# A change to a kernel

A Trainium2 kernel in raw Bass. Each change is traced through the code before it is run; then its result is given, and at the end why.

## The inputs

From the reference program:

~~~python
kernel_name = 'mk_gnn_ffn_d2_gnn_r8_2711c7'
~~~

The reference program's inputs, by name, type and shape:

~~~text
x: float32 [12500, 256]
src: int32 [212500]
dst: int32 [212500]
L0_gnn_W: float32 [256, 256]
L0_gnn_att_src: float32 [4, 64]
L0_gnn_att_dst: float32 [4, 64]
L0_gnn_bias: float32 [256]
L0_ffn_Wr: float32 [256, 8]
L0_ffn_br: float32 [8]
L0_ffn_W1: float32 [8, 256, 256]
L0_ffn_b1: float32 [8, 256]
L0_ffn_g1: float32 [8, 256]
L0_ffn_be1: float32 [8, 256]
L0_ffn_m1: float32 [8, 256]
L0_ffn_v1: float32 [8, 256]
L0_ffn_W2: float32 [8, 256, 256]
L0_ffn_b2: float32 [8, 256]
L0_ffn_g2: float32 [8, 256]
L0_ffn_be2: float32 [8, 256]
L0_ffn_m2: float32 [8, 256]
L0_ffn_v2: float32 [8, 256]
L0_ffn_Wo: float32 [8, 256, 256]
L0_ffn_bo: float32 [8, 256]
L1_gnn_W: float32 [256, 256]
L1_gnn_att_src: float32 [8, 32]
L1_gnn_att_dst: float32 [8, 32]
L1_gnn_bias: float32 [256]
L1_gnn_gamma: float32 [256]
L1_gnn_beta: float32 [256]
L1_ffn_W_gat: float32 [256, 16]
L1_ffn_att_src: float32 [4, 4]
L1_ffn_att_dst: float32 [4, 4]
L1_ffn_b_gat: float32 [16]
L1_ffn_ln_gamma: float32 [16]
L1_ffn_ln_beta: float32 [16]
L1_ffn_W1: float32 [4, 256, 512]
L1_ffn_b1: float32 [4, 512]
L1_ffn_W2: float32 [4, 512, 256]
L1_ffn_b2: float32 [4, 256]
L1_ffn_edge_index: int32 [2, 131072]
~~~

## The kernel

This version passes the check below. Parts that the changes do not touch are left out, as marked.

~~~python
from contextlib import ExitStack
import concourse.bass as bass
from concourse import mybir
ALU = mybir.AluOpType
ACT = mybir.ActivationFunctionType
AX = mybir.AxisListType
F32 = mybir.dt.float32
I32 = mybir.dt.int32
P = 128
NODES, DIM = 12500, 256
NB = -(-NODES // P)
CHUNK = 4
NCH = -(-NB // CHUNK)
ROWS = NCH * CHUNK * P
LAST = NB - (NCH - 1) * CHUNK
KC = DIM // P
# ... lines 17 to 26 left out
HALF = 8
BODY = 2 * HALF
# ... lines 29 to 35 stand in the diff
        self.nc, self.stage, self.stack, self.sems = nc, stage, ExitStack(), []
    def __enter__(self):
# ... lines 38 to 45 left out
    def sb(self, name, shape, dt=F32):
        return self.stack.enter_context(self.nc.sbuf_tensor(f"{self.stage}_{name}", list(shape), dt))
    def ps(self, name, shape, dt=F32):
        return self.stack.enter_context(self.nc.psum_tensor(f"{self.stage}_{name}", list(shape), dt))
    def sem(self, name):
        self.sems.append(self.nc.alloc_semaphore(f"{self.stage}_{name}"))
        return self.sems[-1]
class Link:
    def __init__(self, eng, sem, base=0):
        self.eng, self.sem, self.base, self.n = eng, sem, base, 0
    def on(self, eng):
        self.eng = eng
        return self
    def __call__(self, ins):
        self.n += 1
        ins.then_inc(self.sem, 1)
        self.eng.wait_ge(self.sem, self.base + self.n)
def make_constants(nc, c):
    K = {
        "ident": c.sb("ident", [P, P]), "ones": c.sb("ones", [P, P]),
        "iota": c.sb("iota", [P, P]), "iotai": c.sb("iotai", [P, P], I32),
        "low": c.sb("low", [P, 1]), "eps": c.sb("eps", [P, 1]), "bneps": c.sb("bneps", [P, 1]),
    }
# ... lines 69 to 86 left out
def sort_keys(nc, K, name, src, dst, keys, tag, own, tables):
    M = keys[0].shape[1]
    LB, PB = M.bit_length() - 1, P.bit_length() - 1
    E = src.shape[0]
    full = E // P
    rest = E - full * P
    edges = full + (rest > 0)
# ... lines 94 to 107 left out
        loaded, numbered, made, stepped, turned, moved = (
            c.sem(n) for n in ("loaded", "numbered", "made", "stepped", "turned", "moved"))
# ... lines 110 to 228 left out
class FirstTables:
    SLOTS, LOT, STORES = 7, 8, 4
    def __init__(self, nc, K, name, xin, ws, table, copies):
        self.nc, self.K, self.name, self.ws, self.copies = nc, K, name, ws, copies
        self.xv, self.tv = (t.rearrange("(b p) d -> p b d", p=P) for t in (xin, table))
        self.N = table.shape[0] // P // 2
        self.pairs = [range(s * self.LOT, min(s * self.LOT + self.LOT, self.N)) for s in range(self.SLOTS)]
        assert self.pairs[-1].stop == self.N and len(self.pairs[-1]) > 0
        self.done = [p.stop for p in self.pairs]
    def place(self, c):
        L, C = self.LOT, self.ws.shape[2]
        self.x = [c.sb(f"x{s}", [P, 2, DIM]) for s in range(2 * L)]
        self.xn = [c.sb(f"xn{s}", [P, 2, DIM]) for s in range(L)]
        self.xT = [c.sb(f"xT{h}", [P, KC, 2, P]) for h in range(2)]
        self.rows = [c.sb(f"rows{s}", [P, 2, C]) for s in range(self.STORES)]
        self.stats = c.sb("stats", [P, 2 * L, 6])
        self.mv, self.sd, self.rstd, self.off = ([c.sb(f"{n}{h}", [P, 2 * L, w]) for h in range(2)]
                                                 for n, w in (("mv", 2), ("sd", 1), ("rstd", 1), ("off", 1)))
        self.xTp = [c.ps(f"xTp{h}", [P, KC, 2, P]) for h in range(2)]
        self.hp = [c.ps(f"hp{j}", [P, 512]) for j in range(2)]
        self.x_in = [c.sem(f"x_in{s}") for s in range(2 * L)]
        self.stored = [c.sem(f"stored{s}") for s in range(self.STORES)]
# ... lines 251 to 254 left out
    def load(self, sp):
        self.copies(sp)
        for n in range(self.N):
            s = n % len(self.x)
            if n >= len(self.x):
                sp.wait_ge(self.xn_ready, n - len(self.x) + 1)
            sp.dma_start(self.x[s][:, :, :], self.xv[:, 2 * n:2 * n + 2, :]).then_inc(self.x_in[s], 16)
# ... lines 262 to 269 left out
        nc, mv = self.nc, self.mv[slot % 2]
# ... lines 271 to 295 left out
        def root(slot):
            w, h = 2 * len(self.pairs[slot]), slot % 2
            act.wait_ge(self.var_ready, self.done[slot])
            nc.scalar.activation(self.sd[h][:, 0:w, :], self.mv[h][:, 0:w, 1:2], ACT.Sqrt, bias=self.K["eps"][:, 0:1])\
                .then_inc(self.sd_ready, 1)
# ... lines 301 to 311 left out
        def copy_xT(n):
            act.wait_ge(self.xT_ready, n + 1)
            if n >= 2:
                act.wait_ge(self.h_ready, n - 1)
            nc.scalar.copy(self.xT[n % 2][:, :, :, :], self.xTp[n % 2][:, :, :, :]).then_inc(self.xT_copied, 1)
# ... lines 317 to 338 left out
        def turn(n):
            pe.wait_ge(self.xn_ready, n + 1)
            if n >= 2:
                pe.wait_ge(self.xT_copied, n - 1)
            for k in range(KC):
                for j in range(2):
                    mm = nc.tensor.transpose(self.xTp[n % 2][:, k, j, :], self.xn[n % self.LOT][:, j, k * P:(k + 1) * P],
                                             self.K["ident"][:, :])
            mm.then_inc(self.xT_ready, 1)
# ... lines 348 to 362 left out
class RouterOrder:
    SLOTS, LOCAL, SEP, PIECES, BURST = 6, 4, 32, 7, 7
    def __init__(self, nc, K, c, name, words, src, dst, sorted_keys, seps, firsts, start, count):
        self.nc, self.K, self.src, self.dst, self.start, self.count = nc, K, src, dst, start, count
        self.sorted_keys, self.seps, self.firsts = sorted_keys, seps, firsts
        self.words = sorted_keys.rearrange("(w o) -> w o", o=1)
        E = src.shape[0]
# ... lines 370 to 372 left out
        SEP = self.SEP
# ... lines 374 to 384 left out
        self.below, self.at = c.sb(f"{name}below", [P, NB]), c.sb(f"{name}at", [P, NB])
# ... lines 386 to 392 left out
    def load(self, sp):
        for ap, t in ((self.src, self.srci), (self.dst, self.dsti)):
            sp.dma_start(t[:, :], ap.rearrange("(p c) -> p c", p=P)).then_inc(self.loaded, 16)
# ... lines 396 to 432 left out
    def turn(self, pe, banks, count):
        pe.wait_ge(self.turn_ready, count)
        for q, bank in enumerate(banks):
            for h in range(4):
                mm = self.nc.tensor.transpose(bank[:, h, :], self.keys[0][:, (4 * q + h) * P:(4 * q + h + 1) * P],
                                              self.K["ident"][:, :])
            mm.then_inc(self.turned, 1)
    def vector(self, dve, banks):
        nc, K, keys, M = self.nc, self.K, self.keys, self.M
        tt, ts = nc.vector.tensor_tensor, nc.vector.tensor_scalar
        link = Link(dve, self.made)
        stepped, moved, turned = self.stepped, self.moved, self.turned
# ... lines 445 to 468 left out
        link.n = 2
# ... lines 470 to 536 left out
        below, at, SEP = self.below, self.at, self.SEP
# ... lines 538 to 579 left out
        dve.wait_ge(self.start_in, 32)
        link(tt(self.count[:, :], self.ends[:, :], self.start[:, :], ALU.subtract))
# ... lines 582 to 593 stand in the diff
        X, most = self.X, max(self.G, self.REST)
        self.src = c.sb("resrc", [P, cols], I32)
# ... lines 596 to 602 left out
        self.head0, self.base = c.sb("rehead0", [P, 1], I32), c.sb("rebase", [P, 1], I32)
        self.lead, self.whole, self.goal = (c.sb("re" + n, [P, 1]) for n in ("lead", "whole", "goal"))
# ... lines 605 to 613 stand in the diff
        self.lone, self.run = spare[:, 0:cols], spare[:, cols + 1:2 * cols + 1]
        assert cols - -(-2 * (cols + 1) // X) >= 2 * self.G
    def load_keys(self, sp):
        spans = lambda a: self.sorted_keys[a:a + P * self.cols].rearrange("(p c) -> p c", p=P)
        sp.dma_start(self.dst[:, 1:self.cols + 1], spans(1)).then_inc(self.loaded, 16)
        with self.nc.allow_non_contiguous_dma("one word of each partition"):
            sp.dma_start(self.dst[:, 0:1], spans(0)[:, 0:1]).then_inc(self.loaded, 16)
    def keep_nodes(self, act):
        self.nc.scalar.copy(self.nodes, self.made).then_inc(self.moved, 1)
        act.wait_ge(self.moved, 1)
    SPLIT = 22
    def split_keys(self, dve):
        nc, cols, has, first, tmpn = self.nc, self.cols, self.has, self.first, self.tmpn
        dst, dstf, inner, before = self.dst, self.dstf, self.lone, self.run
        link = Link(dve, self.ready)
        ts, tt, copy = nc.vector.tensor_scalar, nc.vector.tensor_tensor, nc.vector.tensor_copy
# ... lines 630 to 650 left out
        link(nc.vector.scalar_tensor_tensor(out=tmpn[:, :], in0=self.start[:, :], scalar=-1.0,
                                            in1=self.count[:, :], op0=ALU.add, op1=ALU.add))
# ... lines 653 to 655 left out
    def span(self, g):
        return (g * self.G, self.G if g < self.NG else self.REST)
    LOTS, AHEAD = 8, 4
# ... lines 659 to 669 stand in the diff
        for g in range(self.NG + 1):
            col, n = self.span(g)
# ... lines 672 to 674 left out
            for u in range(col, col + n):
# ... lines 676 to 679 left out
                nc.gpsimd.indirect_dma_start(self.rows[:, u, :], None, self.table,
                                             bass.IndirectOffsetOnAxis(ap=self.src[:, u:u + 1], axis=0))\
                    .then_inc(self.rows_in[g % 2], 16)
# ... lines 683 to 690 stand in the diff
        sp.wait_ge(self.piece_done, g + 1)
        sp.dma_start(self.rsum.rearrange("(p c) w -> p c w", p=P)[:, bass.ds(col, n), :],
                     self.rows[:, bass.ds(col, n), :]).then_inc(self.kept, 16)
    def weigh(self, act, g, n):
        act.wait_ge(self.diff_ready, g + 1)
        self.nc.scalar.activation(self.diff[:, :, 0:n, :], self.diff[:, :, 0:n, :], ACT.Exp).then_inc(self.exp_ready, 1)
    HIGHS, SUMS = 11, 3
    def highs(self, dve, g, col, n, landed):
        nc, H, W, X = self.nc, self.H, self.W, self.X
        tt, ts, scan = nc.vector.tensor_tensor, nc.vector.tensor_scalar, nc.vector.tensor_tensor_scan
        link = Link(dve, self.piece, g * (self.HIGHS + self.SUMS))
# ... lines 702 to 714 left out
        link(nc.vector.scalar_tensor_tensor(out=score, in0=score, scalar=SLOPE, in1=score, op0=ALU.mult, op1=ALU.max))
# ... lines 716 to 727 left out
        nc, H, W, D = self.nc, self.H, self.W, self.D
        link = Link(dve, self.piece, g * (self.HIGHS + self.SUMS) + self.HIGHS)
# ... lines 730 to 744 left out
        nc, K, H, W, D, X, NG = self.nc, self.K, self.H, self.W, self.D, self.X, self.NG
        col, n = self.span(NG)
        with Ctx(nc, "rf") as c:
            turned = c.ps("turned", [P, 3, P])
# ... lines 749 to 752 left out
            step = c.sb("step", [P, 2, P])
            met, join = c.sb("met", [P, X]), c.sb("join", [P, 3, W])
# ... lines 755 to 774 left out
                        mm = nc.tensor.transpose(turned[0:W, q, :], t, K["ident"][:, :])
# ... lines 776 to 778 left out
                        mm = nc.tensor.transpose(backp[:, q, :], t[0:W, 0:P], K["ident"][0:W, 0:W])
# ... lines 780 to 836 left out
        parts, at = [], 0
# ... lines 838 to 844 left out
        srcf, low, pads, step = (spare(q) for q in range(2, 6))
# ... lines 846 to 850 left out
        before = c.sb("before", [P, 1])
# ... lines 852 to 866 left out
        here, there, after = nodef[:, 1:cols + 1], nodef[:, 0:cols], nodef[:, 2:cols + 2]
# ... lines 868 to 907 left out
                def turn(g):
                    f, k = groups[g]
                    if g >= 4:
                        pe.wait_ge(taken, g - 3)
                    for j in range(4):
                        mm = nc.tensor.transpose(turnp[g % 4][:, j, :], fields[f][:, k + j, :], K["ident"][:, :])
                    mm.then_inc(turned, 1)
# ... lines 915 to 1004 left out
def sum_messages(nc, K, name, tiles, H, table, lay, sums, room, beside, landed, begun=0):
    W, R, D, G, T = DIM + H, DIM + 2 * H, DIM // H, H // 4, SPAN
    N = tiles // T
    LOTS, LEAD, BANKS, RING = T // LOT, 3, 4, 4
# ... lines 1009 to 1019 left out
        mark, keep = ([side[a][:, :, q] for a in range(2)] for q in range(2))
# ... lines 1021 to 1024 left out
        to = [c.sb(f"to{q}", [P, LOT, P]) for q in range(RING)]
        inn, innt = c.sb("inn", [P, P]), c.sb("innt", [P, T])
        fill, fwd, ad, bwd = (c.sb(n, [P, G, P]) for n in ("fill", "fwd", "ad", "bwd"))
# ... lines 1028 to 1175 left out
                        mm = nc.tensor.transpose(backp[:, g * P:(g + 1) * P], low[:, g, :], K["ident"][:, :])
# ... lines 1177 to 1179 left out
                        mm = nc.tensor.transpose(firstp[0:1, g * P:(g + 1) * P], fixc[:, g:g + 1], K["ident"][:, :])
# ... lines 1181 to 1400 left out
    def __init__(self, nc, c, sums, lasts, acc):
        self.nc, self.rows, self.lasts, self.acc = nc, sums.rearrange("r (u w) -> (r u) w", u=LOT), lasts, acc
        self.arrived = [c.sem(f"sums_arrived{s}") for s in range(2)]
        self.ready = c.sem("sums_ready")
        self.b, self.n, self.due = 0, 0, [0, 0]
# ... lines 1406 to 1430 left out
        loaded, ch = s.sem("loaded"), s.sem("ch")
        work = []
        for w, att_src, att_dst, ws, at in layers:
# ... lines 1434 to 1466 left out
def node_tables(nc, K, name, xin, ws, table, bias):
    N, XS, HS = NB // 2, 4, 4
    assert NB % 2 == 0
    C, TW = ws.shape[2], table.shape[1]
    with Ctx(nc, name) as c:
        x = [c.sb(f"x{s}", [P, 2, DIM]) for s in range(XS)]
        xn = [c.sb(f"xn{h}", [P, 2, DIM]) for h in range(2)]
        xT = [c.sb(f"xT{h}", [P, KC, 2, P]) for h in range(2)]
# ... lines 1475 to 1477 left out
        stats = [c.sb(f"stats{h}", [P, 2, 6]) for h in range(2)]
        mv = [c.sb(f"mv{h}", [P, 2, 2]) for h in range(2)]
        sd = [c.sb(f"sd{h}", [P, 2, 1]) for h in range(2)]
        rstd = [c.sb(f"rstd{h}", [P, 2, 1]) for h in range(2)]
        xTp = [c.ps(f"xTp{h}", [P, KC, 2, P]) for h in range(2)]
        hp = [[c.ps(f"hp{h}{j}", [P, 512]) for j in range(2)] for h in range(2)]
        (var_ready, sd_ready, scaled, off_ready, xn_ready, xT_ready, xT_copied, h_ready, h_copied, counted, more_in,
         blank) = (
            c.sem(n) for n in ("var_ready", "sd_ready", "scaled", "off_ready", "xn_ready", "xT_ready", "xT_copied",
                               "h_ready", "h_copied", "counted", "more_in", "blank"))
        x_in = [c.sem(f"x_in{s}") for s in range(XS)]
        stored = [c.sem(f"stored{s}") for s in range(HS)]
        xv = xin.rearrange("(b p) d -> p b d", p=P)
        tv = table.rearrange("(b p) d -> p b d", p=P)
        with nc.Block() as block:
# ... lines 1493 to 1552 left out
                def root(n):
                    act.wait_ge(var_ready, n + 1)
                    nc.scalar.activation(sd[n % 2][:, :, :], mv[n % 2][:, :, 1:2], ACT.Sqrt, bias=K["eps"][:, 0:1])\
                      .then_inc(sd_ready, 1)
                def copy_xT(n):
                    act.wait_ge(xT_ready, n + 1)
                    nc.scalar.copy(xT[n % 2][:, :, :, :], xTp[n % 2][:, :, :, :]).then_inc(xT_copied, 1)
# ... lines 1560 to 1575 left out
            def _(pe):
                def turn(n):
                    pe.wait_ge(xn_ready, n + 1)
                    for k in range(KC):
                        for j in range(2):
                            mm = nc.tensor.transpose(xTp[n % 2][:, k, j, :], xn[n % 2][:, j, k * P:(k + 1) * P],
                                                     K["ident"][:, :])
                    mm.then_inc(xT_ready, 1)
                def multiply(n):
                    pe.wait_ge(xT_copied, n + 1)
                    if n >= 2:
                        pe.wait_ge(h_copied, n - 1)
# ... lines 1588 to 1591 left out
                    mm.then_inc(h_ready, 1)
# ... lines 1593 to 1598 left out
            def _(pool):
                for n in range(N):
                    pool.wait_ge(h_copied, n + 1)
# ... lines 1602 to 1610 stand in the diff
    held = lambda n: acc[:, n % KEPT * 2:n % KEPT * 2 + 2, :]
    with Ctx(nc, name) as c:
        rden = c.sb("rden", [P, NB, H])
        begins = c.sb("begins", [P, NB])
        dest = c.sem("dest")
        RH, edges = fill.shape[1], fill.shape[0]
        par = c.sb("par", [P, DIM])
        ring = lambda n, shape, size=R: [c.sb(f"{n}{s}", shape) for s in range(size)]
        x, t = (ring(n, [P, 2, DIM]) for n in "xt")
        room = arena[:, arena.shape[1] - 4 * R * DIM:].rearrange("p (q s j d) -> p q s j d", q=2, s=R, j=2)
# ... lines 1621 to 1627 stand in the diff
            ("stats2", 6), ("mv2", 2), ("sd2", 1), ("rstd2", 1), ("off2", 1)))
        xTp = [c.ps(f"xTp{h}", [P, KC, 2, P]) for h in range(2)]
# ... lines 1630 to 1639 stand in the diff
        xv, ov, tv = blocks(xin), blocks(xout), blocks(table)
        heads = lambda a: a.rearrange("p b (h d) -> p b h d", h=H)
        gains = par[:, :].unsqueeze(1).to_broadcast([P, 2, DIM])
        with nc.Block() as block:
            @block.sync
            def _(sp):
                def load(n):
                    sp.dma_start(x[n % R][:, :, :], xv[:, 2 * n:2 * n + 2, :]).then_inc(x_in[n % R], 16)
                sp.dma_start(par[:, :], gamma.partition_broadcast(P)).then_inc(par_in, 16)
                for n in range(R):
                    load(n)
                for n in range(R, N + LATE):
# ... lines 1652 to 1661 stand in the diff
                    sums.fetch(pool, 2)
                for n in range(N):
                    if n + AHEAD < N:
                        if n + AHEAD >= KEPT:
                            pool.wait_ge(divided, n + AHEAD - KEPT + 1)
# ... lines 1667 to 1680 stand in the diff
                    act.wait_ge(var_ready, n + 1)
                    nc.scalar.activation(sd[n % R][:, :, :], mv[n % R][:, :, 1:2], ACT.Sqrt,
                                         bias=K["eps"][:, 0:1]).then_inc(sd_ready, 1)
                def norm(n):
# ... lines 1685 to 1687 left out
                    for j in range(2):
                        m = nc.scalar.activation(u[n % R][:, j, :], t[n % R][:, j, :], ACT.Identity,
                                                 bias=off[n % R][:, j, :], scale=rstd[n % R][:, j, :])
                    m.then_inc(normed, 1)
                def store(n):
                    act.wait_ge(done, n + 1)
                    act.dma_start(ov[:, 2 * n:2 * n + 2, :], y[n % R][:, :, :]).then_inc(stored[n % R], 16)
                def root2(n):
                    act.wait_ge(var2_ready, n + 1)
                    nc.scalar.activation(sd2[n % R][:, :, :], mv2[n % R][:, :, 1:2], ACT.Sqrt,
                                         bias=K["eps"][:, 0:1]).then_inc(sd2_ready, 1)
                def norm2(n):
                    act.wait_ge(off2_ready, n + 1)
                    if n >= 2:
                        act.wait_ge(xT_ready, n - 1)
                    for j in range(2):
                        m = nc.scalar.activation(xn[n % 2][:, j, :], y[n % R][:, j, :], ACT.Identity,
                                                 bias=off2[n % R][:, j, :], scale=rstd2[n % R][:, j, :])
# ... lines 1706 to 1714 stand in the diff
                for n in range(1, N + 8):
                    for step, lag in ((root, 1), (norm, 2), (store, 3), (root2, 4), (norm2, 5), (copy_xT, 6), (copy_h, 7)):
                        if 0 <= n - lag < N:
                            step(n - lag)
                for s in range(R):
                    act.wait_ge(stored[s], 16 * len(range(s, N, R)))
            @block.tensor
            def _(pe):
                def turn(n):
                    pe.wait_ge(xn_ready, n + 1)
                    if n >= 2:
                        pe.wait_ge(xT_copied, n - 1)
                    for k in range(KC):
                        for j in range(2):
                            mm = nc.tensor.transpose(xTp[n % 2][:, k, j, :], xn[n % 2][:, j, k * P:(k + 1) * P],
                                                     K["ident"][:, :])
                    mm.then_inc(xT_ready, 1)
                def multiply(n):
                    pe.wait_ge(xT_copied, n + 1)
                    if n >= 2:
# ... lines 1735 to 1741 stand in the diff
                for n in range(N):
                    if n + 1 < N:
# ... lines 1744 to 1815 left out
def normalise(nc, K, dve, link, x, stats, mv, sd, rstd, xn, var_ready, sd_ready, passed, count, J):
    for j in range(J):
        m = nc.vector.bn_stats(stats[:, j, :], x[:, j, :])
    link(m)
    dve.sem_inc(passed, 1)
    for j in range(J):
        m = nc.vector.bn_aggr(mv[:, j, :], stats[:, j, :])
    m.then_inc(var_ready, 1)
    dve.wait_ge(sd_ready, count)
    link(nc.vector.reciprocal(rstd[:, 0:J, :], sd[:, 0:J, :]))
    for j in range(J):
        m = nc.vector.tensor_scalar(xn[:, j, :], x[:, j, :], mv[:, j, 0:1], rstd[:, j, :], ALU.subtract, ALU.mult)
    return m
def mixing_weights(nc, c, name, arena, wr, br, w1, b1, bn1, w2, b2, bn2, wo, bo):
    NE = w1.shape[0]
# ... lines 1831 to 1850 left out
def mix_experts(nc, K, name, acc, H, bias, xin, xout, beta, lifted, w, order, sums):
# ... lines 1852 to 1857 left out
    LINKS, XLINKS, AHEAD = 6, 6, 2
    at = lambda i, J: slice(i % HELD * CHUNK, i % HELD * CHUNK + J)
    with Ctx(nc, name) as c:
# ... lines 1861 to 1866 left out
        D = DIM // H
# ... lines 1868 to 1891 left out
                def load(i, J=CHUNK):
                    sp.wait_ge(x_used, i + 1)
                    sp.dma_start(x[:, 0:J, :], xv[:, bass.ds(i * CHUNK + CHUNK, J), :]).then_inc(x_in, 16)
# ... lines 1895 to 1945 left out
                def root(i, J=CHUNK):
                    act.wait_ge(var_ready, i + 1)
                    nc.scalar.activation(sd[:, 0:J, :], mv[:, 0:J, 1:2], ACT.Sqrt, bias=K["eps"][:, 0:1])\
                      .then_inc(sd_ready, 1)
                def copy_xT(i, J=CHUNK):
                    for k in range(KC):
                        act.wait_ge(xT_ready, i * KC + k + 1)
                        nc.scalar.copy(xT[:, k, 0:J * P], tp[k][:, 0:J, :].rearrange("p a b -> p (a b)"))\
                          .then_inc(xT_copied, 1)
                def step(i, J, later):
                    act.wait_ge(scores_ready, i + 1)
                    nc.scalar.activation(wgt[:, 0:J, :], wgt[:, 0:J, :], ACT.Exp).then_inc(exp_ready, 1)
                    for e in range(NE):
                        for l, (pp, hs, ready, done) in enumerate(((h1p, h1s, h1_ready, h1_done),
                                                                   (h2p, h2s, h2_ready, h2_done))):
                            for m in range(KC):
                                act.wait_ge(ready, i * (NE * KC) + e * KC + m + 1)
                                nc.scalar.activation(hs[e % 2][:, m, 0:J * P], pp[m][:, 0:J * P], ACT.Relu,
                                                     bias=shift[:, l, e, m:m + 1], scale=scale[:, l, e, m:m + 1])\
                                  .then_inc(done, 1)
                        if e == 1 and later:
                            root(i + 1, later)
                    if later:
                        copy_xT(i + 1, later)
# ... lines 1970 to 1978 left out
                def turn(i, J=CHUNK):
                    pe.wait_ge(xn_ready, i + 1)
                    for k in range(KC):
                        for j in range(J):
                            mm = nc.tensor.transpose(tp[k][:, j, :], xn[:, j, k * P:(k + 1) * P], K["ident"][:, :])
                        mm.then_inc(xT_ready, 1)
                def arrived(q, i):
                    if i == 0:
                        pe.wait_ge(w["big_in"][q], 16)
# ... lines 1988 to 2122 left out
def expert_weights(nc, c, name, arena, w1, b1, w2, b2):
    NE, _, HID = w1.shape
    HC = HID // P
    at, parts = 0, []
# ... lines 2127 to 2129 left out
    w = {"w1s": parts[0].rearrange("p (e k h) -> p e k h", e=NE, k=KC),
         "w2s": parts[1].rearrange("p (e k h) -> p e k h", e=NE, k=HC),
         "b2s": parts[2].rearrange("p (e d) -> p e d", e=NE), "b1s": c.sb(f"{name}b1s", [P, NE * HC]),
         "w_in": c.sem(f"{name}w_in"), "rest": arena[:, at:]}
# ... lines 2134 to 2138 left out
    def issue(sp):
        with nc.allow_non_contiguous_dma("features of a bias go to the partitions"):
# ... lines 2141 to 2147 stand in the diff
    b1s = w["b1s"][:, :].rearrange("p (e k) -> p e k", e=NE)
# ... lines 2149 to 2180 stand in the diff
                          .then_inc(stored, 16)
                        sp.wait_ge(stored, i * (16 * NE) + 16 * (e + 1))
                        sp.sem_inc(z_free, 1)
                    if g is not None:
                        edges.store(sp, g, g * G, G)
                G, LAG, NG = edges.G, edges.LAG, edges.NG
# ... lines 2187 to 2197 left out
            def _(pool):
                assert edges.LOTS == 2 * NE and (edges.NG + 1) * edges.LOTS - 1 - edges.AHEAD <= (NCH - 1) * 2 * NE + LAST // 2 * NE
# ... lines 2200 to 2250 stand in the diff
                    Q = J // 2
                    for e in range(NE):
# ... lines 2253 to 2262 stand in the diff
                                pe.wait_ge(y_used, i * (2 * NE) + Q * e + j // 2 + (1 if Q == 2 or e == 0 else 2))
                            for k in range(HC):
                                mm = nc.tensor.matmul(yp[j // 2][:, j % 2, :], hs[e % 2][:, k, j * P:(j + 1) * P],
                                                      w2s[:, e, k, :], start=(k == 0), stop=(k == HC - 1))
# ... lines 2267 to 2274 stand in the diff
                step(NCH - 2, CHUNK, LAST)
                step(NCH - 1, LAST, 0)
            @block.vector
            def _(dve):
                dve.sem_inc(h_done, HC)
# ... lines 2280 to 2293 stand in the diff
                        for q in range(Q):
                            dve.wait_ge(y_ready, i * (2 * NE) + Q * e + q + 1)
                            nc.vector.tensor_tensor(zs[e % 2][:, 2 * q:2 * q + 2, :], yp[q][:, :, :],
                                                    b2s[:, e, :].unsqueeze(1).to_broadcast([P, 2, DIM]), ALU.add)\
# ... lines 2298 to 2320 stand in the diff
    N, XS, YS, DS, LATE = NB // 2, 12, 4, 2, 2
    REST = NODES - (NB - 1) * P
    assert NB % 2 == 0 and REST > 0 and all(a % 2 == 0 for a, _ in PARTS)
    with Ctx(nc, name) as c:
        sums = c.sb("sums", [P, NB, X])
# ... lines 2326 to 2515 left out
def gnn_two_layers(nc, a, out):
    def dram(name, shape, dt=F32):
        return nc.dram_tensor(name, shape, dt).ap()
    with Ctx(nc, "k") as c:
# ... lines 2520 to 2548 left out
        E = a["src"].shape[0]
# ... lines 2550 to 2559 left out
        with Ctx(nc, "g0") as g:
# ... lines 2561 to 2564 left out
            acc = g.sb("acc", [P, HELD * CHUNK, DIM + heads[0]])
            places, width = acc[:, :, :].rearrange("p b w -> p (b w)"), DIM + 2 * heads[0]
            slot = places[:, 0:SPAN * width].rearrange("p (t r) -> p t r", r=width)
            landed = [g.sem(f"landed{j}") for j in range(2)]
# ... lines 2569 to 2571 left out
            order = RouterOrder(nc, K, g, "", words, router[0, :], router[1, :], rsorted, dram("rseps", (P, RouterOrder.SEP)),
                                dram("rfirsts", (P,)), rstart, rcount)
            mix_experts(nc, K, "f0", acc, heads[0], a["L0_gnn_bias"], xs[0], xs[2], a["L1_gnn_beta"], xs[1],
# ... lines 2575 to 2580 stand in the diff
            node_tables(nc, K, "g1nt", xs[2], wide[1], htab[1], a["L1_gnn_bias"])
            acc = g.sb("acc", [P, HELD * CHUNK, DIM + heads[1]])
            sum_messages(nc, K, "g1sm", tiles, heads[1], htab[1], lay, sums[1],
# ... lines 2584 to 2590 stand in the diff
            nodes = r.sb("nodes", [P, NB, C])[:, :, :]
            asn, hn, adn = nodes[:, :, 0:H], nodes[:, :, H:H + F], nodes[:, :, H + F:C]
            endi, has = r.sb("endi", [P, NB], I32)[:, :], r.sb("has", [P, NB])[:, :]
# ... lines 2594 to 2601 stand in the diff
_INS = ['x', 'src', 'dst', 'L0_gnn_W', 'L0_gnn_att_src', 'L0_gnn_att_dst', 'L0_gnn_bias', 'L0_ffn_Wr', 'L0_ffn_br',
        'L0_ffn_W1', 'L0_ffn_b1', 'L0_ffn_g1', 'L0_ffn_be1', 'L0_ffn_m1', 'L0_ffn_v1', 'L0_ffn_W2', 'L0_ffn_b2',
# ... lines 2604 to 2623 left out
~~~

## The check

Each version is built for the chip and then run in the instruction-level simulator with its race detector on. The run must end, and the outputs must be finite and agree with the reference within bounds. A version can fail by a data race, a semaphore race, a deadlock, NaN or inf, wrong values, a read of memory that it has not written, or a refusal by the build. The simulator fills memory that was never written with NaN and refuses most reads of bytes that still belong to an earlier tile.

## Change 1, to the kernel above

~~~diff
--- before.py
+++ after.py
@@ -29,7 +29,6 @@
 LOT = 4
 HELD = 21
 SPAN = 32
-PLACED = 58
 EARLY = 20
 class Ctx:
     def __init__(self, nc, stage):
@@ -582,12 +581,12 @@
         yield
 class EdgeSums:
     G, LAG = 46, 3
-    def __init__(self, nc, K, c, cols, H, F, table, sorted_keys, start, count, nodes, made, fill, starti, rsum, endi, has):
+    def __init__(self, nc, K, c, cols, H, F, table, sorted_keys, start, count, nodes, made, fill, rsum, endi, has):
         self.nc, self.K, self.cols, self.H, self.table = nc, K, cols, H, table
         self.nodes, self.made = nodes, made
         self.fill, self.rsum, self.sorted_keys, self.start, self.count = fill, rsum, sorted_keys, start, count
         self.W, self.D, self.X = H + F, F // H, 2 * H + F
-        self.endi, self.has, self.starti = endi, has, starti
+        self.endi, self.has = endi, has
         self.NG = NCH - self.LAG
         self.REST = cols - self.NG * self.G
         assert self.REST > 0 and self.NG % 2 == 0
@@ -605,9 +604,9 @@
         self.meeti, self.goali = c.sb("remeeti", [P, 1], I32), c.sb("regoali", [P, 1], I32)
         self.rows_in = [c.sem(f"rerows_in{j}") for j in range(2)]
         (self.loaded, self.numbered, self.moved, self.ready, self.began_in, self.ad_in, self.piece, self.diff_ready,
-         self.exp_ready, self.piece_done, self.kept, self.placed) = (c.sem("re" + n) for n in (
+         self.exp_ready, self.piece_done, self.kept) = (c.sem("re" + n) for n in (
              "loaded", "numbered", "moved", "ready", "began_in", "ad_in", "piece", "diff_ready", "exp_ready",
-             "piece_done", "kept", "placed"))
+             "piece_done", "kept"))
         every = self.rows[:, :, :].rearrange("p c w -> p (c w)")
         spare = every[:, cols * X - 2 * (cols + 1):]
         self.dst, self.dstf = spare[:, 0:cols + 1].bitcast(I32), spare[:, cols + 1:2 * (cols + 1)]
@@ -659,11 +658,6 @@
     def fetch(self, pool, outputs):
         nc, G = self.nc, self.G
         nc.gpsimd.iota(self.base[:, :], [[0, 1]], base=0, channel_multiplier=self.cols).then_inc(self.numbered, 1)
-        pool.wait_ge(self.moved, 1)
-        for b in range(PLACED, NB):
-            nc.gpsimd.indirect_dma_start(self.fill, bass.IndirectOffsetOnAxis(ap=self.starti[:, b:b + 1], axis=0),
-                                         self.nodes[:, b, self.X - self.H:self.X], None, bounds_check=P * self.cols - 1,
-                                         oob_is_err=False).then_inc(self.placed, 16)
         pool.wait_ge(self.ready, self.SPLIT)
         nc.gpsimd.indirect_dma_start(self.began[:, :], None, self.table,
                                      bass.IndirectOffsetOnAxis(ap=self.head0[:, 0:1], axis=0)).then_inc(self.began_in, 16)
@@ -683,8 +677,6 @@
     def load(self, sp, g, col, n):
         if g > 0:
             sp.wait_ge(self.diff_ready, g)
-        else:
-            sp.wait_ge(self.placed, 16 * (NB - PLACED))
         sp.dma_start(self.ad[:, 0:n, :], self.fill.rearrange("(p c) w -> p c w", p=P)[:, bass.ds(col, n), :])\
           .then_inc(self.ad_in, 16)
     def store(self, sp, g, col, n):
@@ -1602,9 +1594,9 @@
                     pool.dma_start(tv[:, 2 * n:2 * n + 2, :], rows[n % HS][:, :, 0:TW]).then_inc(stored[n % HS], 16)
                 for s in range(HS):
                     pool.wait_ge(stored[s], 16 * len(range(s, N, HS)))
-def finish_and_route(nc, K, name, acc, H, xin, xout, gamma, ws, table, keep, arena, sums, start, count, fill, starti):
+def finish_and_route(nc, K, name, acc, H, xin, xout, gamma, ws, table, keep, arena, sums, start, count, fill, starti, turned):
     D = DIM // H
-    N, R, AHEAD, LATE = NB // 2, 4, 10, 8
+    N, R, AHEAD, LATE, TURNED = NB // 2, 4, 24, 8, 7
     C, TW = ws.shape[2], table.shape[1]
     assert NB % 2 == 0 and TW == C
     KEPT = HELD * CHUNK // 2
@@ -1621,7 +1613,7 @@
         y, u = ([room[:, q, s, :, :] for s in range(R)] for q in range(2))
         at = arena.shape[1] - 4 * R * DIM - 4 * DIM
         xn = [arena[:, at + s * 2 * DIM:at + (s + 1) * 2 * DIM].rearrange("p (j d) -> p j d", j=2) for s in range(2)]
-        xT = ring("xT", [P, KC, 2, P], 2)
+        xT = ring("xT", [P, KC, 2, P])
         stats, mv, sd, rstd, off = (ring(n, [P, 2, w]) for n, w in (
             ("stats", 6), ("mv", 2), ("sd", 1), ("rstd", 1), ("off", 1)))
         stats2, mv2, sd2, rstd2, off2 = (ring(n, [P, 2, w]) for n, w in (
@@ -1630,10 +1622,10 @@
         hp = [c.ps(f"hp{h}", [P, 2, C]) for h in range(2)]
         (par_in, inverted, divided, counted, var_ready, sd_ready, scaled, off_ready, normed, gained, done,
          counted2, var2_ready, sd2_ready, scaled2, off2_ready, xn_ready, xT_ready, xT_copied, h_ready, h_copied,
-         kept, placed) = (c.sem(n) for n in (
+         kept, placed, xT_kept) = (c.sem(n) for n in (
              "par_in", "inverted", "divided", "counted", "var_ready", "sd_ready", "scaled", "off_ready",
              "normed", "gained", "done", "counted2", "var2_ready", "sd2_ready", "scaled2", "off2_ready", "xn_ready",
-             "xT_ready", "xT_copied", "h_ready", "h_copied", "kept", "placed"))
+             "xT_ready", "xT_copied", "h_ready", "h_copied", "kept", "placed", "xT_kept"))
         x_in = [c.sem(f"x_in{s}") for s in range(R)]
         stored = [c.sem(f"stored{s}") for s in range(R)]
         blocks = lambda d: d.rearrange("(b p) d -> p b d", p=P)
@@ -1652,10 +1644,16 @@
                     if n < N:
                         sp.wait_ge(done, n - R + 1)
                         load(n)
+                    if 0 <= n - TURNED < N:
+                        m = n - TURNED
+                        sp.wait_ge(xT_copied, m + 1)
+                        sp.dma_start(turned[m], xT[m % R][:, :, :, :].rearrange("p k j t -> p (k j t)"))\
+                          .then_inc(xT_kept, 16)
                     if n >= LATE:
                         m = n - LATE
                         sp.wait_ge(h_copied, m + 1)
                         sp.dma_start(tv[:, 2 * m:2 * m + 2, :], keep[:, 2 * m:2 * m + 2, :]).then_inc(kept, 16)
+                sp.wait_ge(xT_kept, 16 * N)
             @block.gpsimd
             def _(pool):
                 for n in range(AHEAD):
@@ -1667,14 +1665,13 @@
                         sums.fetch(pool, 2)
                     if n == 0:
                         pool.wait_ge(dest, 4)
-                    if 2 * n < PLACED:
-                        pool.wait_ge(h_copied, n + 1)
-                    for b in range(2 * n, min(2 * n + 2, PLACED)):
+                    pool.wait_ge(h_copied, n + 1)
+                    for b in range(2 * n, 2 * n + 2):
                         nc.gpsimd.indirect_dma_start(fill, bass.IndirectOffsetOnAxis(ap=starti[:, b:b + 1], axis=0),
                                                      keep[:, b, C - RH:C], None, bounds_check=edges - 1,
                                                      oob_is_err=False).then_inc(placed, 16)
                 pool.wait_ge(kept, 16 * N)
-                pool.wait_ge(placed, 16 * PLACED)
+                pool.wait_ge(placed, 16 * NB)
             @block.scalar
             def _(act):
                 def root(n):
@@ -1706,9 +1703,10 @@
                     m.then_inc(xn_ready, 1)
                 def copy_xT(n):
                     act.wait_ge(xT_ready, n + 1)
-                    if n >= 2:
-                        act.wait_ge(h_ready, n - 1)
-                    nc.scalar.copy(xT[n % 2][:, :, :, :], xTp[n % 2][:, :, :, :]).then_inc(xT_copied, 1)
+                    if n >= R:
+                        act.wait_ge(h_ready, n - R + 1)
+                        act.wait_ge(xT_kept, 16 * (n - R + 1))
+                    nc.scalar.copy(xT[n % R][:, :, :, :], xTp[n % 2][:, :, :, :]).then_inc(xT_copied, 1)
                 def copy_h(n):
                     act.wait_ge(h_ready, n + 1)
                     nc.scalar.copy(keep[:, 2 * n:2 * n + 2, :], hp[n % 2][:, :, :]).then_inc(h_copied, 1)
@@ -1735,7 +1733,7 @@
                         pe.wait_ge(h_copied, n - 1)
                     for j in range(2):
                         for k in range(KC):
-                            mm = nc.tensor.matmul(hp[n % 2][:, j, :], xT[n % 2][:, k, j, :], ws[:, k, :],
+                            mm = nc.tensor.matmul(hp[n % 2][:, j, :], xT[n % R][:, k, j, :], ws[:, k, :],
                                                   start=(k == 0), stop=(k == KC - 1))
                     mm.then_inc(h_ready, 1)
                 turn(0)
@@ -2141,7 +2139,7 @@
             for o, d in loads:
                 sp.dma_start(o, d).then_inc(w["w_in"], 16)
     return w, issue
-def expert_outputs(nc, K, name, xin, z, w, edges, room):
+def expert_outputs(nc, K, name, turned, z, w, edges, room):
     w1s, w2s, b2s, w_in = w["w1s"], w["w2s"], w["b2s"], w["w_in"]
     NE, HC = w1s.shape[1], w2s.shape[2]
     NT = CHUNK * P
@@ -2149,32 +2147,32 @@
     hid = w["rest"][:, 0:2 * HC * NT].rearrange("p (q k t) -> p q k t", q=2, k=HC)
     at = 2 * HC * NT + 2 * CHUNK * DIM
     outs = w["rest"][:, 2 * HC * NT:at].rearrange("p (q j d) -> p q j d", q=2, j=CHUNK)
-    xT = w["rest"][:, at:at + KC * NT].rearrange("p (k t) -> p k t", k=KC)
-    LINKS = 2
+    xT = [t.rearrange("p (k t) -> p k t", k=KC) for t in (w["rest"][:, at:at + KC * NT], room[:, 0:KC * NT])]
+    HALF_T = NT // 2
     with Ctx(nc, name) as c:
-        x, xn = room[:, 0:CHUNK * DIM].rearrange("p (j d) -> p j d", j=CHUNK), c.sb("xn", [P, CHUNK, DIM])
         zs = [outs[:, j, :, :] for j in range(2)]
         hs = [hid[:, j, :, :] for j in range(2)]
-        stats, mv = c.sb("stats", [P, CHUNK, 6]), c.sb("mv", [P, CHUNK, 2])
-        sd, rstd = c.sb("sd", [P, CHUNK, 1]), c.sb("rstd", [P, CHUNK, 1])
         hp = [c.ps(f"hp{m}", [P, NT]) for m in range(HC)]
         yp = [c.ps(f"yp{m}", [P, 2, DIM]) for m in range(2)]
-        tp = [c.ps(f"tp{m}", [P, CHUNK, P]) for m in range(2)]
-        names = ("x_in", "var_ready", "sd_ready", "xn_ready", "xT_ready", "xT_copied", "h_ready", "h_done",
-                 "y_ready", "y_used", "z_ready", "z_free", "stored", "passed", "ch")
-        (x_in, var_ready, sd_ready, xn_ready, xT_ready, xT_copied, h_ready, h_done, y_ready, y_used, z_ready,
-         z_free, stored, passed, ch) = (c.sem(n) for n in names)
-        xv = xin.rearrange("(b p) d -> p b d", p=P)
+        names = ("h_ready", "h_done", "y_ready", "y_used", "z_ready", "z_free", "stored")
+        h_ready, h_done, y_ready, y_used, z_ready, z_free, stored = (c.sem(n) for n in names)
+        xT_in = [c.sem(f"xT_in{j}") for j in range(2)]
         zv = z.rearrange("(b p) f -> p b f", p=P)
         with nc.Block() as block:
             @block.sync
             def _(sp):
-                sp.dma_start(x[:, :, :], xv[:, 0:CHUNK, :]).then_inc(x_in, 16)
+                def load(i, J):
+                    for q in range(J // 2):
+                        sp.dma_start(xT[i % 2][:, :, q * HALF_T:(q + 1) * HALF_T],
+                                     turned[i * (CHUNK // 2) + q].rearrange("p (k t) -> p k t", k=KC))\
+                          .then_inc(xT_in[i % 2], 16)
+                load(0, CHUNK)
                 edges.load_keys(sp)
                 def step(i, J, later, g=None):
                     if later:
-                        sp.wait_ge(xn_ready, i + 1)
-                        sp.dma_start(x[:, 0:later, :], xv[:, bass.ds(i * CHUNK + CHUNK, later), :]).then_inc(x_in, 16)
+                        if i > 0:
+                            sp.wait_ge(h_ready, i * (NE * HC))
+                        load(i + 1, later)
                     for e in range(NE):
                         sp.wait_ge(z_ready, i * NE + e + 1)
                         sp.dma_start(zv[:, bass.ds(i * CHUNK, J), e * DIM:(e + 1) * DIM], zs[e % 2][:, 0:J, :])\
@@ -2200,51 +2198,31 @@
                 edges.fetch(pool, y_ready)
             @block.scalar
             def _(act):
-                def root(i, J=CHUNK):
-                    act.wait_ge(var_ready, i + 1)
-                    nc.scalar.activation(sd[:, 0:J, :], mv[:, 0:J, 1:2], ACT.Sqrt, bias=K["eps"][:, 0:1])\
-                      .then_inc(sd_ready, 1)
-                def copy_xT(i, J=CHUNK):
-                    for k in range(KC):
-                        act.wait_ge(xT_ready, i * KC + k + 1)
-                        nc.scalar.copy(xT[:, k, 0:J * P], tp[k][:, 0:J, :].rearrange("p a b -> p (a b)"))\
-                          .then_inc(xT_copied, 1)
-                def step(i, J, later, g=None):
+                def step(i, J, g=None):
                     for e in range(NE):
                         for m in range(HC):
                             act.wait_ge(h_ready, i * (NE * HC) + e * HC + m + 1)
                             nc.scalar.activation(hs[e % 2][:, m, 0:J * P], hp[m][:, 0:J * P], ACT.Gelu,
                                                  bias=b1s[:, e, m:m + 1])\
                               .then_inc(h_done, 1)
-                        if e == 1 and later:
-                            root(i + 1, later)
                         if e == 2 and g is not None:
                             edges.weigh(act, g, edges.G)
-                    if later:
-                        copy_xT(i + 1, later)
                 edges.keep_nodes(act)
                 act.wait_ge(w_in, 16 * w["loads"])
-                root(0)
-                copy_xT(0)
                 for i in range(edges.LAG):
-                    step(i, CHUNK, CHUNK)
-                for g in range(0, edges.NG - 2):
-                    step(g + edges.LAG, CHUNK, CHUNK, g)
-                step(NCH - 2, CHUNK, LAST, edges.NG - 2)
-                step(NCH - 1, LAST, 0, edges.NG - 1)
+                    step(i, CHUNK)
+                for g in range(0, edges.NG - 1):
+                    step(g + edges.LAG, CHUNK, g)
+                step(NCH - 1, LAST, edges.NG - 1)
             @block.tensor
             def _(pe):
-                def turn(i, J=CHUNK):
-                    pe.wait_ge(xn_ready, i + 1)
-                    for k in range(KC):
-                        for j in range(J):
-                            mm = nc.tensor.transpose(tp[k][:, j, :], xn[:, j, k * P:(k + 1) * P], K["ident"][:, :])
-                        mm.then_inc(xT_ready, 1)
+                def arrived(i, J):
+                    pe.wait_ge(xT_in[i % 2], 16 * (CHUNK // 2) * (i // 2) + 16 * (J // 2))
                 def hidden(i, e, J):
                     for m in range(HC):
                         pe.wait_ge(h_done, i * (NE * HC) + e * HC + m + 1)
                         for k in range(KC):
-                            mm = nc.tensor.matmul(hp[m][:, 0:J * P], w1s[:, e, k, m * P:(m + 1) * P], xT[:, k, 0:J * P],
+                            mm = nc.tensor.matmul(hp[m][:, 0:J * P], w1s[:, e, k, m * P:(m + 1) * P], xT[i % 2][:, k, 0:J * P],
                                                   start=(k == 0), stop=(k == KC - 1))
                         mm.then_inc(h_ready, 1)
                 def step(i, J, later):
@@ -2253,10 +2231,8 @@
                         if e + 1 < NE:
                             hidden(i, e + 1, J)
                         elif later:
-                            pe.wait_ge(xT_copied, (i + 1) * KC + KC)
+                            arrived(i + 1, later)
                             hidden(i + 1, 0, later)
-                        if e == NE - 2 and later:
-                            turn(i + 1, later)
                         pe.wait_ge(h_done, i * (NE * HC) + (e + 2) * HC)
                         for j in range(J):
                             if j % 2 == 0:
@@ -2267,8 +2243,7 @@
                             if j % 2:
                                 mm.then_inc(y_ready, 1)
                 pe.wait_ge(w_in, 16 * w["loads"])
-                turn(0)
-                pe.wait_ge(xT_copied, KC)
+                arrived(0, CHUNK)
                 hidden(0, 0, CHUNK)
                 for i in range(0, NCH - 2):
                     step(i, CHUNK, CHUNK)
@@ -2280,14 +2255,7 @@
                 dve.sem_inc(y_used, 2)
                 dve.sem_inc(z_free, 2)
                 dve.wait_ge(w_in, 16 * w["loads"])
-                def normal(i, J=CHUNK):
-                    link = Link(dve, ch, i * LINKS)
-                    dve.wait_ge(x_in, i * 16 + 16)
-                    normalise(nc, K, dve, link, x, stats, mv, sd, rstd, xn, var_ready, sd_ready, passed, i + 1,
-                              J)\
-                        .then_inc(xn_ready, 1)
-                    assert link.n == LINKS
-                def step(i, J, later, g=None, pair=None, half=0):
+                def step(i, J, g=None, pair=None, half=0):
                     Q = J // 2
                     for e in range(NE):
                         dve.wait_ge(z_free, i * NE + e + 1)
@@ -2298,23 +2266,20 @@
                               .then_inc(y_used, 1)
                         dve.wait_ge(y_used, i * (2 * NE) + Q * (e + 1) + 2)
                         dve.sem_inc(z_ready, 1)
-                        if e == 0 and later:
-                            normal(i + 1, later)
                         if e == 1 and g is not None:
                             edges.highs(dve, g, g * G, G, (edges.rows_in[half], pair * (16 * G) + 16 * G))
                         if e == 3 and g is not None:
                             edges.sums(dve, g, g * G, G)
                 G, LAG, NG = edges.G, edges.LAG, edges.NG
                 assert NE == 4
-                normal(0)
                 edges.split_keys(dve)
                 for i in range(LAG):
-                    step(i, CHUNK, CHUNK)
+                    step(i, CHUNK)
                 for t in range(0, NG // 2 - 1):
                     for half in range(2):
-                        step(t * 2 + (LAG + half), CHUNK, CHUNK, t * 2 + half, t, half)
-                step(NCH - 2, CHUNK, LAST, NG - 2, NG // 2 - 1, 0)
-                step(NCH - 1, LAST, 0, NG - 1, NG // 2 - 1, 1)
+                        step(t * 2 + (LAG + half), CHUNK, t * 2 + half, t, half)
+                step(NCH - 2, CHUNK, NG - 2, NG // 2 - 1, 0)
+                step(NCH - 1, LAST, NG - 1, NG // 2 - 1, 1)
 def choose_and_sum(nc, K, name, rsum, endi, has, H, NE, asn, adn, hn, bias, gamma, beta, xin, z, out, arena):
     F, X = H * NE, 2 * H + H * NE
     PARTS = ((0, 8), (8, 24), (24, 56), (56, NB))
@@ -2575,6 +2540,7 @@
                         mixing, order, Sums(nc, g, sums[0], lasts, acc))
         C = F + 2 * H
         table = dram("rtab", (NB * P, C))
+        turned = dram("turned", (NB // 2, P, KC * 2 * P))
         made = arena[:, NE * a["L1_ffn_W1"].shape[2] * (KC + DIM // P) + NE * DIM:][:, 0:NB * C]\
             .rearrange("p (b w) -> p b w", w=C)
         with Ctx(nc, "g1") as g:
@@ -2584,7 +2550,7 @@
                          acc[:, :, :].rearrange("p b w -> p (b w)"), load_experts,
                          [g.sem(f"landed{a}") for a in range(2)])
             finish_and_route(nc, K, "g1fa", acc, heads[1], xs[1], xs[3], a["L1_gnn_gamma"], wide[2],
-                             table, made, arena, Sums(nc, g, sums[1], lasts, acc), rstart, rcount, fill, starti)
+                             table, made, arena, Sums(nc, g, sums[1], lasts, acc), rstart, rcount, fill, starti, turned)
         with Ctx(nc, "r") as r:
             f = "L1_ffn_"
             z = dram("z", (ROWS, NE * DIM))
@@ -2594,8 +2560,8 @@
             rsum = dram("rsum", (RE, C))
             with Ctx(nc, "re") as e:
                 edges = EdgeSums(nc, K, e, rcols, H, F, table, rsorted, rstart, rcount, nodes, made, fill,
-                                 starti, rsum, endi, has)
-                expert_outputs(nc, K, "f1", xs[3], z, experts, edges, room)
+                                 rsum, endi, has)
+                expert_outputs(nc, K, "f1", turned, z, experts, edges, room)
                 edges.finish()
             choose_and_sum(nc, K, "cs", rsum, endi, has, H, NE, asn, adn, hn, a[f + "b_gat"], a[f + "ln_gamma"],
                            a[f + "ln_beta"], xs[3], z, out, arena)
~~~

### Trace

1. The hunks, in order.
 - `PLACED` is removed. `EdgeSums` loses `starti`, the semaphore `placed`, the 40 late scatters in `fetch`, and the `placed` wait in `load`.
 - `finish_and_route` gains `turned`. AHEAD goes 10 to 24, and TURNED is 7.
 - Its `xT` ring grows from 2 to 4 slots of [P, KC, 2, P], and the semaphore `xT_kept` is added.
 - Its sync queue stores each `xT` to DRAM `turned[m]`. Its pool queue scatters all 98 blocks.
 - Its `copy_xT` gets new guards, and its matmul reads `xT[n % R]`.
 - `expert_outputs` loses normalising, transposes and the `tp` banks. It loads `turned` into two `xT` buffers (arena rest and `room`) under `xT_in[0..1]`.
 - `turned` is allocated as (49, 128, 512), and the calls are adjusted.

2. Constants: NB = 98, NCH = 25, LAST = 2. In `finish_and_route`, N = 49, R = 4, KEPT = 42.

3. Are late scatters lost? The pool loop runs n = 0..48 and, after `pool.wait_ge(h_copied, n + 1)`, scatters b = 2n and 2n+1, so all of 0..97. The end wait is 16 * 98 = 1568, matching 98 DMAs. `fill` is therefore complete before the block ends, and the dropped `placed` wait in `EdgeSums.load` has nothing left to guard.

4. Does AHEAD = 24 stall? Before scatter n the pool fetches n + 24. From n = 18 it waits for `divided` at n - 17. `copy_h(n)` runs at scalar trip n + 7, when `root(n + 6)` has been issued, so tiles to about n + 6 must have been fetched; n + 24 covers that. The 24 held tiles fit in 42 places. The inside of `sums.fetch` is left out; no cycle shows in the printed lines.

5. `turned` layout. The store writes "p (k j t)": 2 * 2 * 128 = 512 floats, matching `turned[m]`. The load views it as k = 2, t = 256 and places it at columns q*256..q*256+255, so block 4i + 2q + j of k lands at column (2q + j)*128. That is the order the hidden matmuls expect. The last chunk, i = 24 with J = 2, reads `turned[48]` only. The values are y*rstd2 + off2 with the same eps, the normalised xs[3] that the old block computed. Shapes and meaning agree.

6. `xT` ring data hazards. `copy_xT(m)` for m >= 4 waits for `h_ready` at m - 3, so the matmul of tile m - 4 has finished reading slot m % 4. It also waits `act.wait_ge(xT_kept, 16 * (n - R + 1))`, meant to say that the store of tile m - 4 has finished reading. Does that wait say so?

7. Which increments can reach `xT_kept`? Every store uses the single semaphore `xT_kept` with +16. Take m = 10: the wait is for 112, meant for stores 0..6.
 - Store 7 is issued by sync at trip 14, which waits for `done` >= 11 and `xT_copied` >= 8.
 - Tile 7 was copied at scalar trip 13, three trips before `copy_xT(10)` at trip 16. Tile 10's `done` precedes `norm2(10)` at trip 15.
 - Sync's trip 13 waits for `h_copied` >= 6, met by `copy_h(5)` at scalar trip 12.

 So store 7 can be in flight at this wait. Store 8 (trip 15, `done` >= 12, `h_copied` >= 7) can be too, since nothing there awaits `copy_xT(10)`. No line makes sync wait for one `xT_kept` before issuing the next store.

8. Does queue order rescue it? Both stores go out on the sync queue. The Trainium skill's DMA page states that completion is not FIFO per issuing engine. It also states that two in-flight DMAs sharing one semaphore can let a wait for 16*(k+1) pass before DMA k has landed, because the next one's early increments fill the count. Here 112 can be met by part of store 6 plus part of store 7. `copy_xT(10)` would then overwrite slot 2 while store 6 still reads it. The neighbours in this function avoid exactly this: `x_in[n % R]` and `stored[n % R]` are one per slot, while `kept` and `placed` are only awaited at their totals. `sp.wait_ge(xT_kept, 16 * N)` is a total and sound; the intermediate waits are not.

9. Could the ring deadlock? `copy_xT(m)` needs store m - 4, issued at sync trip m + 3 after `done` >= m and, one trip earlier, `h_copied` >= m - 5. Both come before scalar trip m + 6. No cycle.

10. `expert_outputs`, semaphore `xT_in`. `arrived(i, J)` waits for 32*(i//2) + 16*(J//2): 32 at i = 0 and 1, 64 at i = 2, 384 + 16 = 400 at i = 24. Twelve full even chunks plus one DMA give 400. Load i + 1 reuses the slot of chunk i - 1 after `h_ready` >= i*(NE*HC), by which time PE has passed `arrived(i - 1)` and finished all its hidden matmuls. Loads of two chunks never mix on one semaphore, so this pair is sound.

11. `load(0, CHUNK)` now writes arena rest at `at` with no wait, while `keep_nodes` reads `made`, which starts at that same rest. Overlap needs 98*C > 2*HC*512 + 2048. C = 6H here, and `rows` holds over 1012*C floats per partition in SBUF. For HC = 2 the bound is 4096, so C would have to be 42 or more; 1013*42*4 is about 170 KB before the rest. HC and H are not worked out here, so this is unlikely though not closed. `room[:, 0:1024]` is the size of the old `x`.

12. Removed blocks. `x_in`, `var_ready`, `sd_ready`, `xn_ready`, `xT_ready`, `xT_copied`, `passed` and `ch` vanish with their waits. The scalar calls cover i = 0..2, then g + 3 for g = 0..20, then 24. The vector calls cover the same 25 chunks with matching g. Two PSUM tiles are freed. The ring adds 4 KiB per partition; the total cannot be formed.

13. Weighing. Layout, counts, scatter and loop lengths hold. The fault is `xT_kept`: waits from m = 4 on can be met by increments of different stores in flight together. A race detector should report it as a semaphore race, ahead of the slot overwrite that it permits. The main doubt is whether the checker treats same-queue completions as ordered; the per-slot semaphores elsewhere suggest that it does not.

Verdict before the run: it fails with a semaphore race (chance of passing: 20 in 100).

### Result

The version failed with a semaphore race.

~~~text
SemaphoreRace: Activation (I-71816) waits for semaphore $137 g1fa_xT_kept >= 16, which can be met by SP (I-70719) (incremented it to 16) and also by SP (I-70735) (incremented it to 64): on hardware the wait may pass after either.
~~~

## Trying a fix

Steps 7 and 8 found this fault. The message shows its first case: `copy_xT(4)` waits for 16, meant for store 0, while store 3, which raises `xT_kept` to 64, is unordered with it. One semaphore per `xT` slot is needed, as `x_in` and `stored` have.

~~~diff
--- before.py
+++ after.py
@@ -1623,8 +1623,9 @@
         (par_in, inverted, divided, counted, var_ready, sd_ready, scaled, off_ready, normed, gained, done,
          counted2, var2_ready, sd2_ready, scaled2, off2_ready, xn_ready, xT_ready, xT_copied, h_ready, h_copied,
-         kept, placed, xT_kept) = (c.sem(n) for n in (
+         kept, placed) = (c.sem(n) for n in (
              "par_in", "inverted", "divided", "counted", "var_ready", "sd_ready", "scaled", "off_ready",
              "normed", "gained", "done", "counted2", "var2_ready", "sd2_ready", "scaled2", "off2_ready", "xn_ready",
-             "xT_ready", "xT_copied", "h_ready", "h_copied", "kept", "placed", "xT_kept"))
+             "xT_ready", "xT_copied", "h_ready", "h_copied", "kept", "placed"))
+        xT_kept = [c.sem(f"xT_kept{s}") for s in range(R)]
         x_in = [c.sem(f"x_in{s}") for s in range(R)]
         stored = [c.sem(f"stored{s}") for s in range(R)]
@@ -1649,10 +1650,11 @@
                         sp.wait_ge(xT_copied, m + 1)
                         sp.dma_start(turned[m], xT[m % R][:, :, :, :].rearrange("p k j t -> p (k j t)"))\
-                          .then_inc(xT_kept, 16)
+                          .then_inc(xT_kept[m % R], 16)
                     if n >= LATE:
                         m = n - LATE
                         sp.wait_ge(h_copied, m + 1)
                         sp.dma_start(tv[:, 2 * m:2 * m + 2, :], keep[:, 2 * m:2 * m + 2, :]).then_inc(kept, 16)
-                sp.wait_ge(xT_kept, 16 * N)
+                for s in range(R):
+                    sp.wait_ge(xT_kept[s], 16 * len(range(s, N, R)))
             @block.gpsimd
             def _(pool):
@@ -1706,5 +1708,5 @@
                     if n >= R:
                         act.wait_ge(h_ready, n - R + 1)
-                        act.wait_ge(xT_kept, 16 * (n - R + 1))
+                        act.wait_ge(xT_kept[n % R], 16 * (n // R))
                     nc.scalar.copy(xT[n % R][:, :, :, :], xTp[n % 2][:, :, :, :]).then_inc(xT_copied, 1)
                 def copy_h(n):
~~~

Before `copy_xT(n)`, slot n % R has had n // R stores, and store n waits for that copy through `xT_copied`, so no later increment can meet the wait. The final totals are 13, 12, 12 and 12 stores, 49 in all. Three more semaphores are taken. What remains is a fault hidden behind the first: the left-out part of `sums.fetch` under AHEAD = 24, or the early load into the arena. Chance of passing: 79 in 100.

The patched version passed the check.

The pass confirms that separate slot counts remove the reported race. This cures the fault: the waits guard the same reuse as before, and each count now names one store. The four-slot ring, AHEAD = 24 and the stored transposes all stay, and no overlap that was safe is given up. The printed `kept` and `placed` are awaited at totals, so they need no like mending. The patched version was not run on a chip.

## Why change 1 failed

The deciding rule comes from the Trainium skill's DMA page: increments of two DMAs in flight on one semaphore can together pass a wait meant for the earlier one, and one issuing engine does not complete them in order.

Before the change no printed DMA in `finish_and_route` read `xT`. Its only printed reader was the matmul, guarded by `h_ready`, which TensorE raises in program order.

By that page a chip would be exposed too: a slot could be overwritten while its store still reads it. Corruption itself was not run.

The trace in hindsight. Steps 6 to 8 decided it, and they hold: the intermediate waits are unsound while the total is sound. Their example, m = 10 waiting for 112, recounts correctly; the message shows an earlier case of the same kind.

Step 11 rested on values of HC and H that it did not work out. The patched version keeps the same `load(0, CHUNK)` and arena layout, so its pass settles that overlap for these shapes in the simulator. Step 4 left the inside of `sums.fetch` open and step 12 the space total; the pass settles both, since AHEAD = 24 and the four-slot ring stay. The soundness found for `xT_in` in step 10 agrees with that pass.

To carry over. Where a wait counts only some of the DMAs that raise a semaphore, as before a ring slot is reused, look at each DMA that it does not count. Its increment is safe if it is ordered after the wait, or after the increments that the wait counts; if it is ordered after neither, the count does not identify which DMA finished. One semaphore per slot is one way to get such an order, not the only one, and it works provided the slot's next store is itself ordered in one of these two ways.
